# Tail of the last graph: final state, masked residual, layer-norm statistics, normalisation and stores redistributed over ScalarE, VectorE, GpSimd and the sync queue

A Trainium2 kernel in raw Bass, reviewed for correctness before it was run.

## The reference

~~~python
import numpy as np
import jax
import jax.numpy as jnp
def _softmax(x, axis=-1):
    return jax.nn.softmax(x, axis=axis)
def _gelu(x):
    return jax.nn.gelu(x, approximate=True)
def _silu(x):
    return jax.nn.silu(x)
def _sigmoid(x):
    return jax.nn.sigmoid(x)
def _layernorm(x, axis=-1, eps=1e-05):
    m = jnp.mean(x, axis=axis, keepdims=True)
    v = jnp.var(x, axis=axis, keepdims=True)
    return (x - m) / jnp.sqrt(v + eps)
def _scatter_add(tgt, idx, src, axis=0):
    return tgt.at[idx].add(src)
def _segment_sum(src, seg, n):
    return jax.ops.segment_sum(src, seg, n)
kernel_name = 'mk_adj_resnorm_d1_adj_r2_8797a3'
def setup_inputs(seed: int=0):
    np.random.seed(seed)
    _w = jnp.asarray
    def _rec_inputs():
        import jax
        import jax.numpy as jnp
        _gk = jax.random.key(seed)
        x = -0.0002928 + 1 * jax.random.normal(jax.random.fold_in(_gk, 1), (8, 1024, 128), jnp.float32)
        _w = (1.0 + jnp.arange(1024, dtype=jnp.float32)) ** (-0.5)
        _w = _w / _w.mean()
        _pij = jnp.clip(0.0078125 * _w[:, None] * _w[None, :], 0.0, 1.0)
        _a = jax.random.uniform(jax.random.fold_in(_gk, 2), (8, 1024, 1024)) < _pij
        _af = _a.astype(jnp.float32)
        adj = _af
        _nm = jnp.ones((8, 1024), dtype=bool)
        nodemask = jnp.where(_nm, 1.0, 0.0).astype(jnp.float32)
        return (x, adj, nodemask)
    x, adj, nodemask = _rec_inputs()
    def _L0_gnn_setup():
        import jax, jax.numpy as jnp
        import numpy as np
        B, N, C, L = (32, 512, 128, 4)
        def _gru_cell(m, h, w_ih, w_hh, b_ih, b_hh):
            gx = m @ w_ih.T + b_ih
            gh = h @ w_hh.T + b_hh
            xr, xz, xn = jnp.split(gx, 3, axis=-1)
            hr, hz, hn = jnp.split(gh, 3, axis=-1)
            r = jax.nn.sigmoid(xr + hr)
            z = jax.nn.sigmoid(xz + hz)
            n = jnp.tanh(xn + r * hn)
            return (1.0 - z) * n + z * h
        key = jax.random.key(seed)
        ks = jax.random.split(key, 8)
        x = jax.random.normal(ks[0], (B, N, C), dtype=jnp.float32)
        adj = jax.random.randint(ks[1], (B, N, N), 0, 2).astype(jnp.float32)
        mask = jnp.ones((B, N), dtype=jnp.float32)
        s = 1.0 / np.sqrt(C)
        weight = jax.random.uniform(ks[2], (L, C, C), minval=-s, maxval=s, dtype=jnp.float32)
        w_ih = jax.random.uniform(ks[3], (L, 3 * C, C), minval=-s, maxval=s, dtype=jnp.float32)
        w_hh = jax.random.uniform(ks[4], (L, 3 * C, C), minval=-s, maxval=s, dtype=jnp.float32)
        b_ih = jax.random.uniform(ks[5], (L, 3 * C), minval=-s, maxval=s, dtype=jnp.float32)
        b_hh = jax.random.uniform(ks[6], (L, 3 * C), minval=-s, maxval=s, dtype=jnp.float32)
        return {'x': x, 'adj': adj, 'mask': mask, 'weight': weight, 'w_ih': w_ih, 'w_hh': w_hh, 'b_ih': b_ih, 'b_hh': b_hh}
    _L0_gnn_all = _L0_gnn_setup()
    _L0_gnn_in = {k: v for k, v in _L0_gnn_all.items() if k in ('weight', 'w_ih', 'w_hh', 'b_ih', 'b_hh')}
    del _L0_gnn_all
    return {'x': x, 'adj': adj, 'nodemask': nodemask, 'L0_gnn_weight': _L0_gnn_in['weight'], 'L0_gnn_w_ih': _L0_gnn_in['w_ih'], 'L0_gnn_w_hh': _L0_gnn_in['w_hh'], 'L0_gnn_b_ih': _L0_gnn_in['b_ih'], 'L0_gnn_b_hh': _L0_gnn_in['b_hh']}
def reference(x, adj, nodemask, L0_gnn_weight, L0_gnn_w_ih, L0_gnn_w_hh, L0_gnn_b_ih, L0_gnn_b_hh):
    import jax
    import jax.numpy as jnp
    def _L0_gnn_ref(x, adj, mask, weight, w_ih, w_hh, b_ih, b_hh):
        import jax, jax.numpy as jnp
        import numpy as np
        B, N, C, L = (32, 512, 128, 4)
        def _gru_cell(m, h, w_ih, w_hh, b_ih, b_hh):
            gx = m @ w_ih.T + b_ih
            gh = h @ w_hh.T + b_hh
            xr, xz, xn = jnp.split(gx, 3, axis=-1)
            hr, hz, hn = jnp.split(gh, 3, axis=-1)
            r = jax.nn.sigmoid(xr + hr)
            z = jax.nn.sigmoid(xz + hz)
            n = jnp.tanh(xn + r * hn)
            return (1.0 - z) * n + z * h
        h = x
        for i in range(L):
            hw = jnp.einsum('bnc,cd->bnd', h, weight[i])
            m = jnp.einsum('bjn,bjd->bnd', adj, hw)
            h = _gru_cell(m, h, w_ih[i], w_hh[i], b_ih[i], b_hh[i])
        return h * mask[:, :, None]
    x = _layernorm(x + _L0_gnn_ref(x, adj, nodemask, L0_gnn_weight, L0_gnn_w_ih, L0_gnn_w_hh, L0_gnn_b_ih, L0_gnn_b_hh), axis=-1)
    return x
_drawn_inputs = setup_inputs
def setup_inputs(seed=0):
    import zlib
    import numpy as np
    out = dict(_drawn_inputs(seed))
    spreads = {}
    factors = {}
    for name, (base, spread) in spreads.items():
        noise = np.random.default_rng([zlib.crc32(name.encode()), seed]).standard_normal(out[name].shape)
        drawn = base * np.exp(spread * noise) if base else spread * noise
        out[name] = jnp.asarray(drawn.astype(out[name].dtype))
    for name, factor in factors.items():
        out[name] = (out[name] * factor).astype(out[name].dtype)
    return out
~~~

## The kernel before

This version passed the check below.

Parts that the change does not touch are left out, as marked.

~~~python
from contextlib import ExitStack
import concourse.bass as bass
from concourse import mybir
F32 = mybir.dt.float32
F32R = mybir.dt.float32r
I32 = mybir.dt.int32
U16 = mybir.dt.uint16
BF16 = mybir.dt.bfloat16
ALU = mybir.AluOpType
ACT = mybir.ActivationFunctionType
AX = mybir.AxisListType
P = 128
EPS = 1e-5
def gnn_kernel(nc, x, adj, nodemask, weight, w_ih, w_hh, b_ih, b_hh, out):
    B, N, C = x.shape
    L = weight.shape[0]
    NB = N // P
    H = N // 2
    HB = NB // 2
    G = 3
    PAIRS = B // 2
    STEPS = 2 * L
    HS = 2 * STEPS
    HS_IN = HS - 4
    ctx = ExitStack()
    with ctx:
        def sb(name, shape, dt=F32):
            return ctx.enter_context(nc.sbuf_tensor(name, shape, dt))
        def sem(name):
            return ctx.enter_context(nc.semaphore(name))
# ... lines 31 to 64 left out
        p_S = [ctx.enter_context(nc.psum_tensor(f"p_S{h}", [P, H], F32)) for h in range(2)]
        p_r = ctx.enter_context(nc.psum_tensor("p_r", [P, H], F32))
        p_z = ctx.enter_context(nc.psum_tensor("p_z", [P, H], F32))
        p_hn = ctx.enter_context(nc.psum_tensor("p_hn", [P, H], F32))
        p_xn = ctx.enter_context(nc.psum_tensor("p_xn", [P, H], F32))
        p_tr = [ctx.enter_context(nc.psum_tensor(f"p_tr{h}", [P, HB, P], F32)) for h in range(2)]
        p_start = [(p_r, p_z), (p_hn, p_xn), (p_r, p_z), (p_hn, p_xn)]
        p_rows = p_start[L - 1][1][:, G * C:]
        Q = P // 32
        bounce = nc.dram_tensor("bounce", [2, P, H], F32, kind="Internal").ap()
# ... lines 75 to 122 left out
        d_mul = sem("d_mul")
        h_new = sem("h_new")
        h_hi_made = sem("h_hi_made")
        h_split = sem("h_split")
        h_tr = sem("h_tr")
        h_turned = sem("h_turned")
        bounce_out = [sem(f"bounce_out{h}") for h in range(2)]
# ... lines 130 to 132 left out
        nat_split = sem("nat_split")
        y_added = sem("y_added")
        y_stats = sem("y_stats")
        y_aggr = sem("y_aggr")
        var_eps = sem("var_eps")
        rstd_made = sem("rstd_made")
        y_normed = sem("y_normed")
        shift_made = sem("shift_made")
        y0_normed = sem("y0_normed")
        low_red = sem("low_red")
        low_sum = sem("low_sum")
        flag_made = sem("flag_made")
        z_rest = sem("z_rest")
        n_kept = sem("n_kept")
        h_kept = sem("h_kept")
        g_loaded = sem("g_loaded")
        g_xtr = sem("g_xtr")
        g_xT = sem("g_xT")
        g_s = sem("g_s")
        g_s_out = sem("g_s_out")
        g_gates = sem("g_gates")
        g_rz = sem("g_rz")
        g_n = sem("g_n")
        g_dve = sem("g_dve")
# ... lines 157 to 164 left out
        CHAIN = 5
        g_S = x_in[:, 1].rearrange("p a b -> p (a b)")
        adj_v = adj.rearrange("b (j p) n -> b j p n", p=P)
        x_v = x.rearrange("b (j p) c -> b p j c", p=P)
        out_v = out.rearrange("b (j p) c -> b p j c", p=P)
        def pairs(eng, body):
            body(0, True, False)
            with eng.Fori(1, PAIRS - 1) as p:
                body(p, False, False)
            body(PAIRS - 1, False, True)
        def general(eng, body, stores=False):
            eng.wait_ge(flag_made, 1)
            inexact = eng.value_load(flag[0:1, 0:1], min_val=0, max_val=1)
            if stores:
                eng.wait_ge(out_stored[0], 16 * PAIRS)
                eng.wait_ge(out_stored[1], 16 * (PAIRS + 2))
            with eng.If(inexact != 0):
                with eng.Fori(0, B) as b:
                    body(b)
                if stores:
                    eng.wait_ge(out_stored[1], 16 * (PAIRS + 2 + B))
        def half(h):
            return slice(h * H, (h + 1) * H)
        def quarter(n):
            return slice(n * H // 2, (n + 1) * H // 2)
        LAST_BLOCKS = (slice(0, HB), slice(HB, HB + HB // 2), slice(HB + HB // 2, NB))
        def wait_adj(eng, graph, j, shared=False):
            if not shared:
                eng.wait_ge(adj_ready, NB * graph + j + 1)
            elif j % 2:
                eng.wait_ge(odd_ready, HB * graph + j // 2 + 1)
            else:
                eng.wait_ge(adj_ready, NB * graph + j + 2)
        def by_gate(t):
            return t.rearrange("c (p q) -> c q p", q=G)
        def by_block(t):
            return t.rearrange("c (q p) -> c q p", q=G)
        def store_last(eng, n):
            eng.wait_ge(y_normed, B - 1 + n)
            eng.dma_start(out_v[B - 1][:, LAST_BLOCKS[n]], y[:, 1, LAST_BLOCKS[n]]).then_inc(out_stored[1], 16)
        block = ctx.enter_context(nc.Block())
        @block.sync
        def _(sp):
            def load_layer(l):
                sp.dma_start(w_nat[l][:, 0], weight[l]).then_inc(w_in[l], 16)
                sp.dma_start(w_nat[l][:, 1:1 + G], w_ih[l].rearrange("(p q) d -> p q d", p=P)).then_inc(w_in[l], 16)
                sp.dma_start(w_nat[l][:, 1 + G:], w_hh[l].rearrange("(p q) d -> p q d", p=P)).then_inc(w_in[l], 16)
            def load_rows():
                sp.dma_start(bias_rows[0:L * G], b_ih.rearrange("l (q p) -> (l q) p", p=P)).then_inc(rows_in, 16)
# ... lines 214 to 223 left out
            for j in range(NB):
                wait_adj(sp, 0, j, True)
                sp.dma_start(adj_in[:, j], adj_v[1, j]).then_inc(adj_loaded[j], 16)
            def next_adj(p, s, first, last, blocks):
                for j in blocks:
                    if s == 0:
# ... lines 230 to 235 left out
            def store(p, s):
                sp.wait_ge(y_normed, 2 * p + s + 1)
                sp.dma_start(out_v[2 * p + s], y[:, s]).then_inc(out_stored[s], 16)
            def load_y(p, s, first):
                if not first:
                    sp.wait_ge(out_stored[s], 16 * p)
                sp.dma_start(y[:, s], x_v[2 * p + s]).then_inc(y_loaded[s], 16)
            def send_back(p, g, first):
                for h in range(2):
# ... lines 245 to 251 left out
                    elif g == 0:
                        sp.wait_ge(y_added, 4 * (p - 1) + 2 + h + 1)
                    elif g == STEPS - 1:
                        sp.wait_ge(y_added, 4 * p + h + 1)
                    else:
                        sp.wait_ge(nat_split, HS_IN * p + 2 * (g - 1) + h + 1)
# ... lines 258 to 283 left out
                            sp.wait_ge(xnat_lo, 2 * p + s + 1)
                            sp.dma_start(x_in[:, s], x_v[2 * p + 2 + s]).then_inc(x_loaded[s], 16)
                    elif g == STEPS - 2:
                        next_adj(p, 1, first, False, range(0, 2))
                    elif g == STEPS - 1:
                        next_adj(p, 1, first, False, range(2, NB))
            pairs(sp, body)
            sp.wait_ge(y0_normed, 1)
            sp.dma_start(out_v[B - 2], y[:, 0]).then_inc(out_stored[0], 16)
            for n in (0, 2):
                store_last(sp, n)
            def graph(b):
                sp.dma_start(adj_in[:, :, :], adj_v[b].rearrange("j p n -> p j n")).then_inc(g_loaded, 16)
                sp.dma_start(x_in[:, 0], x_v[b]).then_inc(g_loaded, 16)
                sp.wait_ge(out_stored[1], 16 * (PAIRS + 2) + 16 * b)
                sp.dma_start(y[:, 0], x_v[b]).then_inc(g_loaded, 16)
                sp.wait_ge(g_normed, b + 1)
                sp.dma_start(out_v[b], y[:, 0]).then_inc(out_stored[1], 16)
            general(sp, graph, stores=True)
        @block.tensor
        def _(pe):
            pe.wait_ge(ident_made, 1)
            def transpose_weights(l):
                px, ph = p_start[l]
# ... lines 308 to 337 left out
            def transpose_h(p, g, h):
                pe.wait_ge(h_new, HS * p + 2 * g + h + 1)
                for i in range(HB):
                    n0 = h * H + i * P
                    last = nc.tensor.transpose(p_tr[h][:, i, :], hT[:, g % 2, n0:n0 + P], ident[:, :])
                last.then_inc(h_tr, 1)
            def aggregate(p, g, first):
                l, s = divmod(g, 2)
# ... lines 346 to 388 left out
            def product(bank, w, l, q, v, start, stop):
                product_high(bank, w, l, q, v, start)
                return product_low(bank, w, l, q, v, stop)
            def gates(p, g, h, first, between=None):
                l, s = divmod(g, 2)
                k = 2 * g + h
# ... lines 395 to 428 left out
            def transpose_last(p, n):
                pe.wait_ge(h_new, HS * p + 2 * STEPS + n)
                bank = (p_tr[1], p_S[0][:, :].rearrange("p (i c) -> p i c", c=C))[n]
                for i in range(HB // 2):
                    n0 = H + quarter(n).start + i * P
                    last = nc.tensor.transpose(bank[:, i, :], hT[:, 1, n0:n0 + P], ident[:, :])
                last.then_inc(h_tr, 1)
            def last_step(p):
                g = STEPS - 1
# ... lines 438 to 500 left out
        def _(act):
            def copy(dst, src):
                return nc.scalar.activation(dst, src, ACT.Copy)
            act.wait_ge(sums_zero, 1)
            act.wait_ge(ones_made, 1)
            nc.scalar.activation(act_scratch[:, :], ones[:, :], ACT.Sigmoid)
            def split_w_hh(l):
                act.wait_ge(start_tr, l + 1)
                if l == L - 1:
                    act.wait_ge(rows_out, 1)
                copy(by_gate(wh_hi[:, l]), by_block(p_start[l][1][:, 0:G * C]))
            def split_joined(l):
                act.wait_ge(start_joined, l + 1)
                copy(by_gate(wx_hi[:, l]), by_block(p_start[l][0][:, 0:G * C])).then_inc(start_hi, 1)
            def take_adj(p, s, j, first=False):
                act.wait_ge(adj_loaded[j], 16 * (2 * p + s + 1))
                copy(adj_hi[:, s, j], adj_in[:, j]).then_inc(adj_ready, 2 if first else 1)
            def check_adj(p, s, j, first, wrapped):
                act.wait_ge(adj_loaded[j], 16 * (2 * p + s + 1))
                if not (first and s == 1 and j == 0):
                    act.wait_ge(adj_checked, NB * (2 * p + s - 1) + j)
                column = j if wrapped else NB * (2 * p + s) + j
                nc.scalar.activation(low_words[:, :], adj_in[:, j].bitcast(U16)[:, ::2], ACT.Copy,
                                     accum_out=low_sums[:, bass.ds(column, 1)]).then_inc(adj_checked, 1)
            def split_x(p, s, first):
                act.wait_ge(x_loaded[s], 16 * (p + 1))
                if not first:
                    act.wait_ge(s_done, HS * (p - 1) + 2 * (STEPS - 2 + s) + 2)
                copy(nat_hi[:, s], x_in[:, s]).then_inc(xnat_hi, 1)
            def take_xT(p, s):
                for h in range(2):
                    act.wait_ge(x_tr, 4 * p + 2 * s + h + 1)
                    copy(hT_hi[:, s, half(h)], flat(p_tr[h])).then_inc(xT_hi, 1)
            def take_back(p, g, h):
                act.wait_ge(bounce_back[h], 16 * (STEPS * p + g + 1))
                copy(natural(nat_hi, g % 2, h), back[:, h]).then_inc(nat_hi_made, 1)
            def free_turned(p, g, h, first):
                if not (first and g == 0):
                    act.wait_ge(bounce_out[h], 16 * (STEPS * p + g))
            def gate(dst, bank, done, made, func, b, p, k):
                act.wait_ge(done, HS * p + k + 1)
                nc.scalar.activation(dst, bank, func, bias=b).then_inc(made, 1)
            def s_high(p, g, h):
                act.wait_ge(s_done, HS * p + 2 * g + h + 1)
                copy(S_hi[:, h], p_S[h][:, :]).then_inc(s_hi_made, 1)
            def h_high(p, g, h):
                act.wait_ge(h_new, HS * p + 2 * g + h + 1)
                copy(hT_hi[:, g % 2, half(h)], hT[:, g % 2, half(h)]).then_inc(h_hi_made, 1)
            def scale_blocks(s, blocks):
                for j in blocks:
                    last = nc.scalar.activation(y[:, s, j], y[:, s, j], ACT.Identity, bias=shift[:, s, j:j + 1],
                                                scale=rstd[:, s, j:j + 1])
                return last
            def normalise(p, s, blocks):
                act.wait_ge(shift_made, 2 * p + s + 1)
                last = scale_blocks(s, blocks)
                if blocks.stop == NB:
                    last.then_inc(y_normed, 1)
            def normalise_former(blocks):
                last = scale_blocks(0, blocks)
                if blocks.stop == NB:
                    last.then_inc(y0_normed, 1)
            def last_step(p):
                g, l = STEPS - 1, L - 1
                k = 2 * g
                b_r, b_z = bsum[:, G * l:G * l + 1], bsum[:, G * l + 1:G * l + 2]
                b_n = bias[:, 0, G * l + 2:G * l + 3]
                s_high(p, g, 0)
                free_turned(p, g, 0, False)
                gate(r_sb[:, 0], p_r[:, :], r_done, r_act, ACT.Sigmoid, b_r, p, k)
                gate(z_sb[:, 0], p_z[:, :], z_done, z_act, ACT.Sigmoid, b_z, p, k)
                gate(n_sb[:, 0], t_sb[:, 0], t_add, n_act, ACT.Tanh, b_n, p, k)
                s_high(p, g, 1)
                k += 1
                act.wait_ge(shift_made, B - 1)
                normalise_former(range(0, NB // 4))
                free_turned(p, g, 1, False)
                act.wait_ge(r_done, HS * p + k + 1)
                for n in range(2):
                    nc.scalar.activation(r_sb[:, 1, quarter(n)], p_r[:, quarter(n)], ACT.Sigmoid,
                                         bias=b_r).then_inc(r_act, 1)
                gate(z_sb[:, 1], p_z[:, :], z_done, z_act, ACT.Sigmoid, b_z, p, k)
                for n in range(2):
                    act.wait_ge(t_add, HS * p + k + 1 + n)
                    nc.scalar.activation(n_sb[:, 1, quarter(n)], t_sb[:, 1, quarter(n)], ACT.Tanh,
                                         bias=b_n).then_inc(n_act, 1)
            def body(p, first, last):
                checks = [(p, 1, j, first, False) for j in range(NB)]
                checks += [(p + 1, 0, j, False, last) for j in range(NB)]
                for g in range(STEPS):
                    l, s = divmod(g, 2)
                    if last and g == STEPS - 1:
# ... lines 593 to 658 left out
            take_adj(0, 0, 0, True)
            take_xT(0, 0)
            split_joined(0)
            for l in range(1, L):
                take_adj(0, 0, 2 * l, True)
                split_w_hh(l)
                split_joined(l)
            act.wait_ge(rows_out, 2)
            pairs(act, body)
            normalise_former(range(NB // 4, NB))
            store_last(act, 1)
            def graph(b):
                for h in range(2):
                    act.wait_ge(g_xtr, 2 * b + h + 1)
                    copy(hT[:, 0, half(h)], flat(p_tr[h])).then_inc(g_xT, 1)
                for l in range(L):
                    for h in range(2):
                        act.wait_ge(g_s, 2 * L * b + 2 * l + h + 1)
                        copy(g_S[:, half(h)], p_S[h][:, :]).then_inc(g_s_out, 1)
                    for h in range(2):
                        m = 2 * L * b + 2 * l + h
                        act.wait_ge(g_gates, m + 1)
                        nc.scalar.activation(r_sb[:, 0], p_r[:, :], ACT.Sigmoid, bias=bsum[:, G * l:G * l + 1])
                        nc.scalar.activation(z_sb[:, 0], p_z[:, :], ACT.Sigmoid,
                                             bias=bsum[:, G * l + 1:G * l + 2]).then_inc(g_rz, 1)
                        act.wait_ge(g_dve, CHAIN * m + 2)
                        nc.scalar.activation(n_sb[:, 0], t_sb[:, 0], ACT.Tanh,
                                             bias=bias[:, 0, G * l + 2:G * l + 3]).then_inc(g_n, 1)
            general(act, graph)
        @block.vector
        def _(dve):
            def lo(dst, src, hi):
                return nc.vector.tensor_tensor(dst, src, hi.bitcast(F32), ALU.subtract)
            nc.vector.memset(ones[:, :], 1.0).then_inc(ones_made, 1)
            nc.vector.memset(low_sums[:, :], 0.0).then_inc(sums_zero, 1)
# ... lines 694 to 703 left out
            def take_xT(p, s):
                for h in range(2):
                    dve.wait_ge(xT_hi, 4 * p + 2 * s + h + 1)
                    lo(hT_lo[:, s, half(h)], flat(p_tr[h]), hT_hi[:, s, half(h)]).then_inc(xT_done, 1)
            def take_odd(s, j):
                dve.wait_ge(adj_loaded[j], 16 * (s + 1))
                nc.vector.tensor_copy(adj_hi[:, s, j], adj_in[:, j]).then_inc(odd_ready, 1)
            def take_rows():
                nc.vector.tensor_copy(bias[:, :, :].rearrange("p a b -> p (a b)"), p_rows[:, 0:2 * L * G])
                nc.vector.tensor_copy(mask[:, :], p_rows[:, 2 * L * G:2 * L * G + B * NB]).then_inc(rows_out, 1)
            def turn(p, g, h):
                dve.wait_ge(h_new, HS * p + 2 * g + h + 1)
                nc.vector.transpose(turned[:, h].rearrange("p (m j c) -> p m j c", m=Q, j=HB),
                                    hT[:, g % 2, half(h)].rearrange("p (j r m) -> p m j r", j=HB, m=Q)).then_inc(h_turned, 1)
            def take_back(p, g, h):
                dve.wait_ge(nat_hi_made, HS_IN * p + 2 * g + h + 1)
                lo(natural(nat_lo, g % 2, h), back[:, h], natural(nat_hi, g % 2, h)).then_inc(nat_split, 1)
            def residual(p, s, h):
                if h == 0:
                    dve.wait_ge(y_loaded[s], 16 * (p + 1))
                dve.wait_ge(bounce_back[h], 16 * (STEPS * p + STEPS - 2 + s + 1))
                for i in range(HB):
# ... lines 726 to 728 left out
                    last = nc.vector.scalar_tensor_tensor(after, back[:, h, :, i], mask[:, bass.ds(col, 1)], after,
                                                          ALU.mult, ALU.add)
                last.then_inc(y_added, 1)
            def measure(p, s, h):
                dve.wait_ge(y_added, 4 * p + 2 * s + h + 1)
                for i in range(HB):
                    j = h * HB + i
                    last = nc.vector.bn_stats(stats[:, j], y[:, s, j])
                last.then_inc(y_stats, 1)
            def wait_stats(p, s, h):
                dve.wait_ge(y_stats, 4 * p + 2 * s + h + 1)
            def moments(s, h):
                for j in range(h * HB, (h + 1) * HB):
                    last = nc.vector.bn_aggr(mv[:, s, j], stats[:, j])
                if h == 1:
                    last.then_inc(y_aggr, 1)
            def variance_eps(p, s):
                dve.wait_ge(y_aggr, 2 * p + s + 1)
                nc.vector.tensor_scalar(vare[:, s], mv[:, s, :, 1], EPS, None, ALU.add).then_inc(var_eps, 1)
            def graph_moments(p, s):
                for h in range(2):
                    moments(s, h)
                variance_eps(p, s)
            def make_shift(p, s):
                dve.wait_ge(rstd_made, 2 * p + s + 1)
                nc.vector.scalar_tensor_tensor(shift[:, s], mv[:, s, :, 0], -1.0, rstd[:, s], ALU.mult,
                                               ALU.mult).then_inc(shift_made, 1)
            def s_low(p, g, h):
                dve.wait_ge(s_hi_made, HS * p + 2 * g + h + 1)
                lo(S_lo[:, h], p_S[h][:, :], S_hi[:, h]).then_inc(s_split, 1)
            def new_state(p, g, h):
                dve.wait_ge(d_mul, HS * p + 2 * g + h + 1)
                nc.vector.tensor_tensor(hT[:, g % 2, half(h)], n_sb[:, h], t_sb[:, h], ALU.add).then_inc(h_new, 1)
            def h_low(p, g, h):
                dve.wait_ge(h_hi_made, HS_IN * p + 2 * g + h + 1)
                lo(hT_lo[:, g % 2, half(h)], hT[:, g % 2, half(h)], hT_hi[:, g % 2, half(h)]).then_inc(h_split, 1)
            def mask_low():
                dve.wait_ge(adj_checked, B * NB)
                nc.vector.tensor_reduce(lowf[:, :], low_sums[:, :], AX.X, ALU.max).then_inc(low_red, 1)
            def gated(p, k, h, cols, n=0):
                dve.wait_ge(hn_done, HS * p + k + 1)
                dve.wait_ge(r_act, HS * p + k + 1 + n)
                nc.vector.scalar_tensor_tensor(t_sb[:, h, cols], p_hn[:, cols], bias[:, 1, G * L - 1:G * L],
                                               r_sb[:, h, cols], ALU.add, ALU.mult).then_inc(t_mul, 1)
            def candidate(p, k, h, cols, n=0):
                dve.wait_ge(xn_done, HS * p + k + 1)
                dve.wait_ge(t_mul, HS * p + k + 1 + n)
                nc.vector.tensor_tensor(t_sb[:, h, cols], p_xn[:, cols], t_sb[:, h, cols], ALU.add).then_inc(t_add, 1)
            def last_normalise(n):
                dve.wait_ge(rstd_made, B + n)
                for j in range(LAST_BLOCKS[n].start, LAST_BLOCKS[n].stop):
                    last = nc.vector.tensor_scalar(y[:, 1, j], y[:, 1, j], mv[:, 1, j, 0:1], rstd[:, 1, j:j + 1],
                                                   ALU.subtract, ALU.mult)
                last.then_inc(y_normed, 1)
            def last_variance(p, n):
                blocks = LAST_BLOCKS[n]
                dve.wait_ge(y_stats, 4 * p + 2 + n + 1)
                for j in range(blocks.start, blocks.stop):
                    last = nc.vector.bn_aggr(mv[:, 1, j], stats[:, j])
                last.then_inc(y_aggr, 1)
                dve.wait_ge(y_aggr, 2 * p + 1 + n + 1)
                nc.vector.tensor_scalar(vare[:, 1, blocks], mv[:, 1, blocks, 1], EPS, None, ALU.add).then_inc(var_eps, 1)
            def last_half_residual(p):
                dve.wait_ge(y_loaded[1], 16 * (p + 1))
                dve.wait_ge(h_tr, 1)
                for j in range(HB):
                    last = nc.vector.scalar_tensor_tensor(y[:, 1, j], p_tr[0][:, j, :], mask[:, (B - 1) * NB + j:(B - 1) * NB + j + 1],
                                                          y[:, 1, j], ALU.mult, ALU.add)
                last.then_inc(y_added, 1)
            def last_residual(p, n):
                bank = (p_tr[1], p_S[0][:, :].rearrange("p (i c) -> p i c", c=C))[n]
                dve.wait_ge(h_tr, 2 + n)
                for i in range(HB // 2):
                    j = LAST_BLOCKS[1 + n].start + i
                    last = nc.vector.scalar_tensor_tensor(y[:, 1, j], bank[:, i, :], mask[:, (B - 1) * NB + j:(B - 1) * NB + j + 1],
                                                          y[:, 1, j], ALU.mult, ALU.add)
                last.then_inc(y_added, 1)
            def last_measure(p, n):
                dve.wait_ge(y_added, 4 * p + 3 + n + 1)
                for j in range(LAST_BLOCKS[1 + n].start, LAST_BLOCKS[1 + n].stop):
                    last = nc.vector.bn_stats(stats[:, j], y[:, 1, j])
                last.then_inc(y_stats, 1)
            def last_step(p):
                g = STEPS - 1
                k = 2 * g
                whole = slice(0, H)
                s_low(p, g, 0)
                new_state(p, g - 1, 1)
                turn(p, g - 1, 1)
                residual(p, 0, 0)
                measure(p, 0, 0)
                gated(p, k, 0, whole)
                candidate(p, k, 0, whole)
                wait_stats(p, 0, 0)
                moments(0, 0)
                s_low(p, g, 1)
                new_state(p, g, 0)
                residual(p, 0, 1)
                measure(p, 0, 1)
                wait_stats(p, 0, 1)
                moments(0, 1)
                variance_eps(p, 0)
                make_shift(p, 0)
                last_half_residual(p)
                k += 1
                for n in range(2):
                    gated(p, k, 1, quarter(n), n)
                for n in range(2):
                    candidate(p, k, 1, quarter(n), n)
                dve.wait_ge(z_act, HS * p + k + 1)
                nc.vector.tensor_scalar(r_sb[:, 1], z_sb[:, 1], -1.0, 1.0, ALU.mult, ALU.add).then_inc(z_rest, 1)
                measure(p, 1, 0)
                dve.wait_ge(z_rest, 1)
                for n in range(2):
                    dve.wait_ge(n_act, HS * p + k + 1 + n)
                    nc.vector.tensor_tensor(n_sb[:, 1, quarter(n)], r_sb[:, 1, quarter(n)], n_sb[:, 1, quarter(n)],
                                            ALU.mult).then_inc(n_kept, 1)
                for n in range(2):
                    dve.wait_ge(n_kept, n + 1)
                    dve.wait_ge(h_kept, n + 1)
                    cols = slice(H + quarter(n).start, H + quarter(n).stop)
                    nc.vector.tensor_tensor(hT[:, 1, cols], n_sb[:, 1, quarter(n)], t_sb[:, 0, quarter(n)],
                                            ALU.add).then_inc(h_new, 1)
                last_variance(p, 0)
                last_residual(p, 0)
                last_measure(p, 0)
                last_variance(p, 1)
                last_residual(p, 1)
                last_measure(p, 1)
                last_variance(p, 2)
                for n in range(3):
                    last_normalise(n)
            def body(p, first, last):
                for g in range(STEPS):
                    l, s = divmod(g, 2)
                    if last and g == STEPS - 1:
                        last_step(p)
                        break
                    ended = (p, 0) if g == STEPS - 1 else (p - 1, 1) if g == 0 and not first else None
                    if g:
                        new_state(p, g - 1, 1)
                        turn(p, g - 1, 1)
                    elif not first:
                        new_state(p - 1, STEPS - 1, 1)
                        turn(p - 1, STEPS - 1, 1)
                    if l == 0 and not (first and g == 0):
# ... lines 875 to 893 left out
                    for h in range(2):
# ... lines 895 to 897 left out
                        nc.vector.scalar_tensor_tensor(t_sb[:, h], p_hn[:, :], bias[:, 1, G * l + 2:G * l + 3],
                                                       r_sb[:, h], ALU.add, ALU.mult).then_inc(t_mul, 1)
                        dve.wait_ge(xn_done, HS * p + k + 1)
                        dve.wait_ge(t_mul, HS * p + k + 1)
                        nc.vector.tensor_tensor(t_sb[:, h], p_xn[:, :], t_sb[:, h], ALU.add).then_inc(t_add, 1)
                        if ended and h == 0:
                            residual(*ended, 0)
# ... lines 905 to 945 left out
            dve.wait_ge(rows_out, 1)
            nc.vector.tensor_tensor(bsum[:, :], bias[:, 0], bias[:, 1], ALU.add).then_inc(rows_out, 1)
            pairs(dve, body)
            def graph(b):
                for l in range(L):
                    for h in range(2):
# ... lines 952 to 954 left out
                        nc.vector.scalar_tensor_tensor(t, p_hn[:, :], bias[:, 1, G * l + 2:G * l + 3],
                                                       r_sb[:, 0], ALU.add, ALU.mult).then_inc(g_dve, 1)
                        dve.wait_ge(g_dve, CHAIN * m + 1)
                        nc.vector.tensor_tensor(t, p_xn[:, :], t, ALU.add).then_inc(g_dve, 1)
                        dve.wait_ge(g_n, m + 1)
                        nc.vector.tensor_tensor(t, hT[:, 0, half(h)], n, ALU.subtract).then_inc(g_dve, 1)
                        dve.wait_ge(g_dve, CHAIN * m + 3)
                        nc.vector.tensor_tensor(t, z, t, ALU.mult).then_inc(g_dve, 1)
                        dve.wait_ge(g_dve, CHAIN * m + 4)
                        nc.vector.tensor_tensor(hT[:, 0, half(h)], n, t, ALU.add).then_inc(g_dve, 1)
                    dve.wait_ge(g_tr, L * b + l + 1)
                    for h in range(2):
# ... lines 967 to 984 left out
                dve.wait_ge(g_aggr, b + 1)
                nc.vector.tensor_scalar(vare[:, 0], mv[:, 0, :, 1], EPS, None, ALU.add).then_inc(g_var, 1)
                dve.wait_ge(g_rstd, b + 1)
                for j in range(NB):
# ... lines 989 to 993 left out
        def _(pool):
            nc.gpsimd.memset(ident[:, :], 0.0).then_inc(ident_zero, 1)
            pool.wait_ge(ident_zero, 1)
            nc.gpsimd.affine_select(out=ident[:, :], in_=ident[:, :], compare_op=ALU.not_equal, fill=1.0,
                                    base=0, pattern=[[-1, P]], channel_multiplier=1).then_inc(ident_made, 1)
            nc.gpsimd.memset(mhalf[:, :], -0.5)
            def inverse_deviation(p, s):
                pool.wait_ge(var_eps, 2 * p + s + 1)
                nc.gpsimd.tensor_tensor(rstd[:, s], vare[:, s], mhalf[:, :], ALU.pow).then_inc(rstd_made, 1)
            def body(p, first, last):
                for g in range(STEPS):
                    l, s = divmod(g, 2)
                    if l == 0:
                        for h in range(2):
                            pool.wait_ge(xT_done, 4 * p + 2 * s + h + 1)
                            nc.gpsimd.tensor_tensor(hT[:, s, half(h)], hT_hi[:, s, half(h)].bitcast(F32),
                                                    hT_lo[:, s, half(h)].bitcast(F32), ALU.add).then_inc(xT_whole, 1)
                    for h in range(1 if last and g == STEPS - 1 else 2):
                        k = 2 * g + h
                        if l == 0:
                            pool.wait_ge(xT_whole, 4 * p + k + 1)
                        pool.wait_ge(n_act, HS * p + k + 1)
                        nc.gpsimd.tensor_tensor(t_sb[:, h], hT[:, s, half(h)], n_sb[:, h],
                                                ALU.subtract).then_inc(d_sub, 1)
                        pool.wait_ge(d_sub, HS * p + k + 1)
                        nc.gpsimd.tensor_tensor(t_sb[:, h], z_sb[:, h], t_sb[:, h],
                                                ALU.mult).then_inc(d_mul, 1)
                    if g in (1, 2) and not first:
                        inverse_deviation(p - 1, g - 1)
                    elif g == STEPS - 1 and last:
                        inverse_deviation(p, 0)
            pairs(pool, body)
            pool.wait_ge(z_act, HS * PAIRS)
            pool.wait_ge(h_new, HS * PAIRS - 1)
            for n in range(2):
                cols = slice(H + quarter(n).start, H + quarter(n).stop)
                nc.gpsimd.tensor_tensor(t_sb[:, 0, quarter(n)], z_sb[:, 1, quarter(n)], hT[:, 1, cols],
                                        ALU.mult).then_inc(h_kept, 1)
            for n, blocks in enumerate(LAST_BLOCKS):
                pool.wait_ge(var_eps, B + n)
                nc.gpsimd.tensor_tensor(rstd[:, 1, blocks], vare[:, 1, blocks],
                                        mhalf[:, 0:blocks.stop - blocks.start], ALU.pow).then_inc(rstd_made, 1)
            def graph(b):
                pool.wait_ge(g_var, b + 1)
                nc.gpsimd.tensor_tensor(rstd[:, 0], vare[:, 0], mhalf[:, :], ALU.pow).then_inc(g_rstd, 1)
            general(pool, graph)
_INS = ['x', 'adj', 'nodemask', 'L0_gnn_weight', 'L0_gnn_w_ih', 'L0_gnn_w_hh', 'L0_gnn_b_ih', 'L0_gnn_b_hh']
def kernel(**inputs):
    import numpy as _np
    import concourse.bacc as _bacc
    from concourse import mybir as _mybir
# ... lines 1045 to 1047 left out
    for name in _INS:
        a = _np.ascontiguousarray(inputs[name])
        arrays[f"in_{name}_dram"] = a
        args.append(nc.dram_tensor(f"in_{name}_dram", a.shape, _mybir.dt.from_np(a.dtype), kind="ExternalInput").ap())
    out = nc.dram_tensor("out_0_dram", inputs["x"].shape, _mybir.dt.float32, kind="ExternalOutput").ap()
# ... lines 1053 to 1056 left out
~~~

## The change

The change shortens the serial tail after the last GRU step by moving work off VectorE. GpSimd forms the last first-half state and adds the masked residual for blocks 0–3. ScalarE applies the mask to the turned state and does most of the normalising. VectorE handles the second-half residual and statistics first, then those of the first half. The last graph leaves in two stores, and dedicated `last_*` semaphores carry the hand-offs.

~~~diff
--- before.py
+++ after.py
@@ -143,8 +143,16 @@
         low_sum = sem("low_sum")
         flag_made = sem("flag_made")
         z_rest = sem("z_rest")
         n_kept = sem("n_kept")
+        tr_masked = sem("tr_masked")
+        last_added = sem("last_added")
+        last_stats = sem("last_stats")
+        last_aggr = sem("last_aggr")
+        last_var = sem("last_var")
+        last_rstd = sem("last_rstd")
+        last_shift = sem("last_shift")
+        last_normed = sem("last_normed")
         h_kept = sem("h_kept")
         g_loaded = sem("g_loaded")
         g_xtr = sem("g_xtr")
         g_xT = sem("g_xT")
@@ -176,19 +184,18 @@
             eng.wait_ge(flag_made, 1)
             inexact = eng.value_load(flag[0:1, 0:1], min_val=0, max_val=1)
             if stores:
                 eng.wait_ge(out_stored[0], 16 * PAIRS)
-                eng.wait_ge(out_stored[1], 16 * (PAIRS + 2))
+                eng.wait_ge(out_stored[1], 16 * (PAIRS + 1))
             with eng.If(inexact != 0):
                 with eng.Fori(0, B) as b:
                     body(b)
                 if stores:
-                    eng.wait_ge(out_stored[1], 16 * (PAIRS + 2 + B))
+                    eng.wait_ge(out_stored[1], 16 * (PAIRS + 1 + B))
         def half(h):
             return slice(h * H, (h + 1) * H)
         def quarter(n):
             return slice(n * H // 2, (n + 1) * H // 2)
-        LAST_BLOCKS = (slice(0, HB), slice(HB, HB + HB // 2), slice(HB + HB // 2, NB))
         def wait_adj(eng, graph, j, shared=False):
             if not shared:
                 eng.wait_ge(adj_ready, NB * graph + j + 1)
             elif j % 2:
@@ -198,11 +205,10 @@
         def by_gate(t):
             return t.rearrange("c (p q) -> c q p", q=G)
         def by_block(t):
             return t.rearrange("c (q p) -> c q p", q=G)
-        def store_last(eng, n):
-            eng.wait_ge(y_normed, B - 1 + n)
-            eng.dma_start(out_v[B - 1][:, LAST_BLOCKS[n]], y[:, 1, LAST_BLOCKS[n]]).then_inc(out_stored[1], 16)
+        LAST_ROWS = slice(HB, NB)
+        FORMER_ROWS = slice(0, HB)
         block = ctx.enter_context(nc.Block())
         @block.sync
         def _(sp):
             def load_layer(l):
@@ -289,14 +295,16 @@
                         next_adj(p, 1, first, False, range(2, NB))
             pairs(sp, body)
             sp.wait_ge(y0_normed, 1)
             sp.dma_start(out_v[B - 2], y[:, 0]).then_inc(out_stored[0], 16)
-            for n in (0, 2):
-                store_last(sp, n)
+            sp.wait_ge(last_normed, 1)
+            sp.dma_start(out_v[B - 1][:, LAST_ROWS], y[:, 1, LAST_ROWS]).then_inc(out_stored[1], 16)
+            sp.wait_ge(last_normed, 3)
+            sp.dma_start(out_v[B - 1][:, FORMER_ROWS], y[:, 1, FORMER_ROWS]).then_inc(out_stored[1], 16)
             def graph(b):
                 sp.dma_start(adj_in[:, :, :], adj_v[b].rearrange("j p n -> p j n")).then_inc(g_loaded, 16)
                 sp.dma_start(x_in[:, 0], x_v[b]).then_inc(g_loaded, 16)
-                sp.wait_ge(out_stored[1], 16 * (PAIRS + 2) + 16 * b)
+                sp.wait_ge(out_stored[1], 16 * (PAIRS + 1) + 16 * b)
                 sp.dma_start(y[:, 0], x_v[b]).then_inc(g_loaded, 16)
                 sp.wait_ge(g_normed, b + 1)
                 sp.dma_start(out_v[b], y[:, 0]).then_inc(out_stored[1], 16)
             general(sp, graph, stores=True)
@@ -555,12 +563,15 @@
                 act.wait_ge(shift_made, 2 * p + s + 1)
                 last = scale_blocks(s, blocks)
                 if blocks.stop == NB:
                     last.then_inc(y_normed, 1)
-            def normalise_former(blocks):
-                last = scale_blocks(0, blocks)
-                if blocks.stop == NB:
-                    last.then_inc(y0_normed, 1)
+            def mask_turned(blocks):
+                act.wait_ge(h_tr, 1)
+                for j in blocks:
+                    last = nc.scalar.activation(n_sb[:, 0, j * C:(j + 1) * C], p_tr[0][:, j, :], ACT.Copy,
+                                                scale=mask[:, (B - 1) * NB + j:(B - 1) * NB + j + 1])
+                if blocks.stop == HB:
+                    last.then_inc(tr_masked, 1)
             def last_step(p):
                 g, l = STEPS - 1, L - 1
                 k = 2 * g
                 b_r, b_z = bsum[:, G * l:G * l + 1], bsum[:, G * l + 1:G * l + 2]
@@ -571,16 +582,16 @@
                 gate(z_sb[:, 0], p_z[:, :], z_done, z_act, ACT.Sigmoid, b_z, p, k)
                 gate(n_sb[:, 0], t_sb[:, 0], t_add, n_act, ACT.Tanh, b_n, p, k)
                 s_high(p, g, 1)
                 k += 1
-                act.wait_ge(shift_made, B - 1)
-                normalise_former(range(0, NB // 4))
+                mask_turned(range(0, HB // 2))
                 free_turned(p, g, 1, False)
                 act.wait_ge(r_done, HS * p + k + 1)
                 for n in range(2):
                     nc.scalar.activation(r_sb[:, 1, quarter(n)], p_r[:, quarter(n)], ACT.Sigmoid,
                                          bias=b_r).then_inc(r_act, 1)
                 gate(z_sb[:, 1], p_z[:, :], z_done, z_act, ACT.Sigmoid, b_z, p, k)
+                mask_turned(range(HB // 2, HB))
                 for n in range(2):
                     act.wait_ge(t_add, HS * p + k + 1 + n)
                     nc.scalar.activation(n_sb[:, 1, quarter(n)], t_sb[:, 1, quarter(n)], ACT.Tanh,
                                          bias=b_n).then_inc(n_act, 1)
@@ -664,10 +675,14 @@
                 split_w_hh(l)
                 split_joined(l)
             act.wait_ge(rows_out, 2)
             pairs(act, body)
-            normalise_former(range(NB // 4, NB))
-            store_last(act, 1)
+            act.wait_ge(shift_made, B - 1)
+            scale_blocks(0, range(NB)).then_inc(y0_normed, 1)
+            act.wait_ge(last_shift, 1)
+            scale_blocks(1, range(HB, NB)).then_inc(last_normed, 1)
+            act.wait_ge(last_shift, 2)
+            scale_blocks(1, range(0, HB // 2)).then_inc(last_normed, 1)
             def graph(b):
                 for h in range(2):
                     act.wait_ge(g_xtr, 2 * b + h + 1)
                     copy(hT[:, 0, half(h)], flat(p_tr[h])).then_inc(g_xT, 1)
@@ -773,72 +788,58 @@
             def candidate(p, k, h, cols, n=0):
                 dve.wait_ge(xn_done, HS * p + k + 1)
                 dve.wait_ge(t_mul, HS * p + k + 1 + n)
                 nc.vector.tensor_tensor(t_sb[:, h, cols], p_xn[:, cols], t_sb[:, h, cols], ALU.add).then_inc(t_add, 1)
-            def last_normalise(n):
-                dve.wait_ge(rstd_made, B + n)
-                for j in range(LAST_BLOCKS[n].start, LAST_BLOCKS[n].stop):
-                    last = nc.vector.tensor_scalar(y[:, 1, j], y[:, 1, j], mv[:, 1, j, 0:1], rstd[:, 1, j:j + 1],
-                                                   ALU.subtract, ALU.mult)
-                last.then_inc(y_normed, 1)
-            def last_variance(p, n):
-                blocks = LAST_BLOCKS[n]
-                dve.wait_ge(y_stats, 4 * p + 2 + n + 1)
-                for j in range(blocks.start, blocks.stop):
-                    last = nc.vector.bn_aggr(mv[:, 1, j], stats[:, j])
-                last.then_inc(y_aggr, 1)
-                dve.wait_ge(y_aggr, 2 * p + 1 + n + 1)
-                nc.vector.tensor_scalar(vare[:, 1, blocks], mv[:, 1, blocks, 1], EPS, None, ALU.add).then_inc(var_eps, 1)
-            def last_half_residual(p):
-                dve.wait_ge(y_loaded[1], 16 * (p + 1))
-                dve.wait_ge(h_tr, 1)
-                for j in range(HB):
-                    last = nc.vector.scalar_tensor_tensor(y[:, 1, j], p_tr[0][:, j, :], mask[:, (B - 1) * NB + j:(B - 1) * NB + j + 1],
-                                                          y[:, 1, j], ALU.mult, ALU.add)
-                last.then_inc(y_added, 1)
             def last_residual(p, n):
                 bank = (p_tr[1], p_S[0][:, :].rearrange("p (i c) -> p i c", c=C))[n]
                 dve.wait_ge(h_tr, 2 + n)
                 for i in range(HB // 2):
-                    j = LAST_BLOCKS[1 + n].start + i
+                    j = HB + n * (HB // 2) + i
                     last = nc.vector.scalar_tensor_tensor(y[:, 1, j], bank[:, i, :], mask[:, (B - 1) * NB + j:(B - 1) * NB + j + 1],
                                                           y[:, 1, j], ALU.mult, ALU.add)
                 last.then_inc(y_added, 1)
             def last_measure(p, n):
-                dve.wait_ge(y_added, 4 * p + 3 + n + 1)
-                for j in range(LAST_BLOCKS[1 + n].start, LAST_BLOCKS[1 + n].stop):
+                dve.wait_ge(y_added, 4 * p + 2 + n + 1)
+                for j in range(HB + n * (HB // 2), HB + (n + 1) * (HB // 2)):
                     last = nc.vector.bn_stats(stats[:, j], y[:, 1, j])
-                last.then_inc(y_stats, 1)
+                last.then_inc(last_stats, 1)
+            def last_moments(rows, made):
+                for j in range(rows.start, rows.stop):
+                    last = nc.vector.bn_aggr(mv[:, 1, j], stats[:, j])
+                last.then_inc(last_aggr, 1)
+                dve.wait_ge(last_aggr, made)
+                nc.vector.tensor_scalar(vare[:, 1, rows], mv[:, 1, rows, 1], EPS, None, ALU.add).then_inc(last_var, 1)
+            def make_last_shift(rows, made):
+                dve.wait_ge(last_rstd, made)
+                nc.vector.scalar_tensor_tensor(shift[:, 1, rows], mv[:, 1, rows, 0], -1.0, rstd[:, 1, rows], ALU.mult,
+                                               ALU.mult).then_inc(last_shift, 1)
             def last_step(p):
                 g = STEPS - 1
                 k = 2 * g
                 whole = slice(0, H)
                 s_low(p, g, 0)
                 new_state(p, g - 1, 1)
                 turn(p, g - 1, 1)
+                gated(p, k, 0, whole)
+                candidate(p, k, 0, whole)
                 residual(p, 0, 0)
                 measure(p, 0, 0)
-                gated(p, k, 0, whole)
-                candidate(p, k, 0, whole)
                 wait_stats(p, 0, 0)
                 moments(0, 0)
+                residual(p, 0, 1)
                 s_low(p, g, 1)
-                new_state(p, g, 0)
-                residual(p, 0, 1)
                 measure(p, 0, 1)
                 wait_stats(p, 0, 1)
                 moments(0, 1)
                 variance_eps(p, 0)
-                make_shift(p, 0)
-                last_half_residual(p)
                 k += 1
                 for n in range(2):
                     gated(p, k, 1, quarter(n), n)
                 for n in range(2):
                     candidate(p, k, 1, quarter(n), n)
                 dve.wait_ge(z_act, HS * p + k + 1)
                 nc.vector.tensor_scalar(r_sb[:, 1], z_sb[:, 1], -1.0, 1.0, ALU.mult, ALU.add).then_inc(z_rest, 1)
-                measure(p, 1, 0)
+                make_shift(p, 0)
                 dve.wait_ge(z_rest, 1)
                 for n in range(2):
                     dve.wait_ge(n_act, HS * p + k + 1 + n)
                     nc.vector.tensor_tensor(n_sb[:, 1, quarter(n)], r_sb[:, 1, quarter(n)], n_sb[:, 1, quarter(n)],
@@ -848,17 +849,25 @@
                     dve.wait_ge(h_kept, n + 1)
                     cols = slice(H + quarter(n).start, H + quarter(n).stop)
                     nc.vector.tensor_tensor(hT[:, 1, cols], n_sb[:, 1, quarter(n)], t_sb[:, 0, quarter(n)],
                                             ALU.add).then_inc(h_new, 1)
-                last_variance(p, 0)
-                last_residual(p, 0)
-                last_measure(p, 0)
-                last_variance(p, 1)
-                last_residual(p, 1)
-                last_measure(p, 1)
-                last_variance(p, 2)
-                for n in range(3):
-                    last_normalise(n)
+                for n in range(2):
+                    last_residual(p, n)
+                    last_measure(p, n)
+                dve.wait_ge(last_stats, 2)
+                last_moments(LAST_ROWS, 1)
+                dve.wait_ge(last_added, 1)
+                for j in range(HB):
+                    last = nc.vector.bn_stats(stats[:, j], y[:, 1, j])
+                last.then_inc(last_stats, 1)
+                make_last_shift(LAST_ROWS, 1)
+                dve.wait_ge(last_stats, 3)
+                last_moments(FORMER_ROWS, 2)
+                make_last_shift(FORMER_ROWS, 2)
+                for j in range(HB // 2, HB):
+                    last = nc.vector.tensor_scalar(y[:, 1, j], y[:, 1, j], mv[:, 1, j, 0:1], rstd[:, 1, j:j + 1],
+                                                   ALU.subtract, ALU.mult)
+                last.then_inc(last_normed, 1)
             def body(p, first, last):
                 for g in range(STEPS):
                     l, s = divmod(g, 2)
                     if last and g == STEPS - 1:
@@ -1017,8 +1026,12 @@
                                                 ALU.subtract).then_inc(d_sub, 1)
                         pool.wait_ge(d_sub, HS * p + k + 1)
                         nc.gpsimd.tensor_tensor(t_sb[:, h], z_sb[:, h], t_sb[:, h],
                                                 ALU.mult).then_inc(d_mul, 1)
+                        if last and g == STEPS - 1:
+                            pool.wait_ge(d_mul, HS * p + k + 1)
+                            nc.gpsimd.tensor_tensor(hT[:, s, half(h)], n_sb[:, h], t_sb[:, h],
+                                                    ALU.add).then_inc(h_new, 1)
                     if g in (1, 2) and not first:
                         inverse_deviation(p - 1, g - 1)
                     elif g == STEPS - 1 and last:
                         inverse_deviation(p, 0)
@@ -1028,12 +1041,16 @@
             for n in range(2):
                 cols = slice(H + quarter(n).start, H + quarter(n).stop)
                 nc.gpsimd.tensor_tensor(t_sb[:, 0, quarter(n)], z_sb[:, 1, quarter(n)], hT[:, 1, cols],
                                         ALU.mult).then_inc(h_kept, 1)
-            for n, blocks in enumerate(LAST_BLOCKS):
-                pool.wait_ge(var_eps, B + n)
-                nc.gpsimd.tensor_tensor(rstd[:, 1, blocks], vare[:, 1, blocks],
-                                        mhalf[:, 0:blocks.stop - blocks.start], ALU.pow).then_inc(rstd_made, 1)
+            pool.wait_ge(tr_masked, 1)
+            pool.wait_ge(y_loaded[1], 16 * PAIRS)
+            nc.gpsimd.tensor_tensor(y[:, 1, FORMER_ROWS], y[:, 1, FORMER_ROWS],
+                                    n_sb[:, 0].rearrange("p (j c) -> p j c", c=C), ALU.add).then_inc(last_added, 1)
+            for n, rows in enumerate((LAST_ROWS, FORMER_ROWS)):
+                pool.wait_ge(last_var, n + 1)
+                nc.gpsimd.tensor_tensor(rstd[:, 1, rows], vare[:, 1, rows], mhalf[:, 0:HB],
+                                        ALU.pow).then_inc(last_rstd, 1)
             def graph(b):
                 pool.wait_ge(g_var, b + 1)
                 nc.gpsimd.tensor_tensor(rstd[:, 0], vare[:, 0], mhalf[:, :], ALU.pow).then_inc(g_rstd, 1)
             general(pool, graph)
~~~

## The check

The check is the build for the chip, then a run in the instruction-level simulator with its race detector on. The run must end, and the outputs must be finite and agree with the reference within bounds. The ways it can end:

A. it passes
B. a data race: two accesses to the same memory (SBUF, PSUM or DRAM) that nothing orders, a PSUM bank conflict among them
C. a semaphore race: a wait that different increments can meet, or an increment or clear that is not ordered with a wait and can change what the wait sees
D. deadlock or hang: instructions wait on each other for ever, whether the build finds the cycle, the simulator stops, or the run times out
E. NaN or inf turns up in an output or on the way
F. wrong values: finite, but they differ from the reference by more than the check allows
G. a read of memory that was never written or still holds another tile's data, or an access out of bounds
H. the build refuses the kernel: no space, an operand or instruction that the hardware rules do not allow, or a check of the builder such as low-precision accumulation
I. the chip stops the program with an error

## The review, before the run

Sizes: NB=8, HB=4, H=512, PAIRS=4, STEPS=8, HS=16. The last step is p=3, g=7, s=1.

**y[:, 1], least trust.** `load_y` on the sync queue fills it with x and signals only `y_loaded[1]`.
- The removed `last_half_residual` began with `dve.wait_ge(y_loaded[1], 16 * (p + 1))`. Both later `last_residual` calls relied on that wait through VectorE program order.
- The wait now exists only on GpSimd: `pool.wait_ge(y_loaded[1], 16 * PAIRS)`, before the add on blocks 0–3.
- `last_residual` reads and writes `y[:, 1, j]` for j=4..7 after only `dve.wait_ge(h_tr, 2 + n)`.

Other paths that could order it:
- `h_tr` comes from PE, which waited on `h_new` 64 and 65, VectorE's own increments.
- `h_kept` is raised by GpSimd before it waits on `y_loaded[1]`.
- `last_added` is raised after that wait, but VectorE waits on it only after both `last_residual` calls.
- The visible ScalarE code has no wait on `y_loaded`. `residual(p, 0, ...)` waits on `y_loaded[0]`, and graph (2,1) needs only `y_loaded[1]` ≥ 48, not 64.
- `bounce_back` belongs to other DMAs. The Trainium skill's "DMA: Bandwidth & Descriptors" page says that sharing a queue does not order completions.

The load was probably issued long before, so the values may well be right. Nothing orders the DMA write with VectorE's access, though.

**last_normed, second suspicion.** ScalarE increments it after blocks 4–7 and again after blocks 0–1. VectorE increments it after blocks 2–3.
- SP waits for 1 and then stores `LAST_ROWS`.
- VectorE's increment follows `last_rstd` 2. That chain runs through GpSimd and VectorE and never through ScalarE's first increment.
- So VectorE's increment can also meet `sp.wait_ge(last_normed, 1)`. The wait for 3 is the total and is sound.
- This comes later in the run than `last_residual`.

**h_new across engines: safe.** GpSimd's increment is number 63. It waits on `n_act` 63, which needs `t_add` 63, issued after `new_state(p, 6, 1)` (number 62). VectorE's 64 and 65 wait on `h_kept`, which follows `pool.wait_ge(h_new, 63)`.

**hT[:, 1, 0:512]: safe.** GpSimd's `d_sub` read is closed by its own wait, and the add waits on `d_mul` 63. Earlier VectorE and ScalarE readers precede `t_add` and `n_act` 63.

**n_sb[:, 0] reuse: safe.** ScalarE overwrites it after `h_tr` 1, hence after the PE transpose and after GpSimd's last read at `h_new` 63. GpSimd reads the masked data after `tr_masked`.

**t_sb[:, 0]: safe.** The `h_kept` products follow the wait on `h_new` 63.

**Counts.**
- `y_added` reaches 13 and 14 for graph 6, then 15 and 16; `last_measure` waits for `4p+3+n`.
- `last_stats` reaches 3 and is waited at 2 and 3.
- `last_aggr`, `last_var`, `last_rstd` and `last_shift` each reach 2 from one engine.
- `rstd_made` and `shift_made` reach 7.
- `out_stored[1]` gets 3+2 = PAIRS+1 stores, which matches `general`.

**stats, mv, vare, rstd, shift: safe.** Blocks 4–7 of `stats` are rewritten after the `y_aggr` 7 wait, and blocks 0–3 later still. ScalarE's old reads of `rstd[:, 1]` and `shift[:, 1]` precede `z_act` 64 and `n_act`.

**PSUM: safe.** ScalarE is the only reader of `p_tr[0]`, after all its transposes. VectorE reads `p_tr[1]` and `p_S[0]` after `h_tr` 2 and 3.

**Deadlock: none found.** ScalarE's wait on `h_tr` 1 needs GpSimd's state, which needs the tanh already issued. `s_high(p, g, 1)` precedes that wait, so PE is not starved of the second half. `residual(p, 0, 1)` before `s_low(p, g, 1)` needs only the g=6 bounce, already turned.

**Shapes and numerics: safe.** `n_sb[:, 0]` viewed as `[P, 4, 128]` matches `y[:, 1, 0:4]`. `ACT.Copy` with a per-partition scale is the affine form that ScalarE provides. Identity with shift = -mean·rstd equals the subtract-then-multiply form. Every buffer read has a writer.

Chances: A 0.09, B 0.62, C 0.22, D 0.02, E 0.01, F 0.01, G 0.01, H 0.02, I 0.00.

Forecast: B

## The result

The version failed with a semaphore race.

~~~text
SemaphoreRace: SP (I-744) waits for semaphore $183 last_normed >= 1, which can be met by Activation (I-4655) (incremented it to 1) and also by DVE (I-6036) (incremented it to 2): on hardware the wait may pass after either.
~~~

## The repair

A later version passed the same check. Against the failing version:

~~~diff
--- before.py
+++ after.py
@@ -146,18 +146,19 @@
         n_kept = sem("n_kept")
         tr_masked = sem("tr_masked")
         last_added = sem("last_added")
         last_stats = sem("last_stats")
         last_aggr = sem("last_aggr")
         last_var = sem("last_var")
         last_rstd = sem("last_rstd")
         last_shift = sem("last_shift")
         last_normed = sem("last_normed")
+        middle_normed = sem("middle_normed")
         h_kept = sem("h_kept")
         g_loaded = sem("g_loaded")
         g_xtr = sem("g_xtr")
         g_xT = sem("g_xT")
         g_s = sem("g_s")
         g_s_out = sem("g_s_out")
         g_gates = sem("g_gates")
         g_rz = sem("g_rz")
         g_n = sem("g_n")
@@ -292,19 +293,20 @@
                     elif g == STEPS - 2:
                         next_adj(p, 1, first, False, range(0, 2))
                     elif g == STEPS - 1:
                         next_adj(p, 1, first, False, range(2, NB))
             pairs(sp, body)
             sp.wait_ge(y0_normed, 1)
             sp.dma_start(out_v[B - 2], y[:, 0]).then_inc(out_stored[0], 16)
             sp.wait_ge(last_normed, 1)
             sp.dma_start(out_v[B - 1][:, LAST_ROWS], y[:, 1, LAST_ROWS]).then_inc(out_stored[1], 16)
-            sp.wait_ge(last_normed, 3)
+            sp.wait_ge(last_normed, 2)
+            sp.wait_ge(middle_normed, 1)
             sp.dma_start(out_v[B - 1][:, FORMER_ROWS], y[:, 1, FORMER_ROWS]).then_inc(out_stored[1], 16)
             def graph(b):
                 sp.dma_start(adj_in[:, :, :], adj_v[b].rearrange("j p n -> p j n")).then_inc(g_loaded, 16)
                 sp.dma_start(x_in[:, 0], x_v[b]).then_inc(g_loaded, 16)
                 sp.wait_ge(out_stored[1], 16 * (PAIRS + 1) + 16 * b)
                 sp.dma_start(y[:, 0], x_v[b]).then_inc(g_loaded, 16)
                 sp.wait_ge(g_normed, b + 1)
                 sp.dma_start(out_v[b], y[:, 0]).then_inc(out_stored[1], 16)
             general(sp, graph, stores=True)
@@ -860,19 +862,19 @@
                     last = nc.vector.bn_stats(stats[:, j], y[:, 1, j])
                 last.then_inc(last_stats, 1)
                 make_last_shift(LAST_ROWS, 1)
                 dve.wait_ge(last_stats, 3)
                 last_moments(FORMER_ROWS, 2)
                 make_last_shift(FORMER_ROWS, 2)
                 for j in range(HB // 2, HB):
                     last = nc.vector.tensor_scalar(y[:, 1, j], y[:, 1, j], mv[:, 1, j, 0:1], rstd[:, 1, j:j + 1],
                                                    ALU.subtract, ALU.mult)
-                last.then_inc(last_normed, 1)
+                last.then_inc(middle_normed, 1)
             def body(p, first, last):
                 for g in range(STEPS):
                     l, s = divmod(g, 2)
                     if last and g == STEPS - 1:
                         last_step(p)
                         break
                     ended = (p, 0) if g == STEPS - 1 else (p - 1, 1) if g == 0 and not first else None
                     if g:
                         new_state(p, g - 1, 1)
~~~

## Which parts matter

Each of these was run through the same check:

- only the part of the repair at lines 155 to 155 (from `h_kept = sem("h_kept")`) of the failing version: failed with a semaphore race, as before
- the repair without its part at lines 301 to 301 (from `sp.wait_ge(last_normed, 3)`) of the failing version: deadlocked ("DeadlockException: Deadlock detected! / simulate(): machine quiescent with 5 timeline(s) still parked — deadlock: /   core 0 I-6660: parked on SemWait { wait: SyncWait { sync_type: semaphore, id: 97, ant_name: Some("barrier_Pool_Activation_PE_DVE_SP_release"), wait_mode: sem_ge_imm, wait_value: Some(1), wait_reg: None }, receive_overhead_ns: 4 }")
- the repair without its part at lines 869 to 869 (from `last.then_inc(last_normed, 1)`) of the failing version: failed with a semaphore race, as before

## Why

**The fault.** `last_normed` is one counter raised by two engines, and SP waits on an intermediate value of it. Three increments reach it, one each from:
- ScalarE, after blocks 4–7: `scale_blocks(1, range(HB, NB)).then_inc(last_normed, 1)`;
- ScalarE, after blocks 0–1: `scale_blocks(1, range(0, HB // 2)).then_inc(last_normed, 1)`;
- VectorE, after blocks 2–3: `last.then_inc(last_normed, 1)`.

SP uses `sp.wait_ge(last_normed, 1)` to mean "blocks 4–7 are normalised" and then stores `LAST_ROWS`. The wait can tell only that some increment arrived.

**Why VectorE's increment can come first.** VectorE issues `make_last_shift(LAST_ROWS, 1)`, and its increment of `last_shift` lets ScalarE start on blocks 4–7. VectorE does not wait for that work. It goes on through `last_moments(FORMER_ROWS, 2)`, the GpSimd `last_rstd` step and `make_last_shift(FORMER_ROWS, 2)`, then normalises blocks 2–3 and increments.

Nothing on that path waits for ScalarE's first `last_normed` increment. ScalarE has four activations for blocks 4–7 to run before it raises the semaphore, and its eight for graph 6, which may start once `shift_made` reaches 7, stand before them in its queue.

The simulated order was harmless: the message says Activation "incremented it to 1" and DVE "incremented it to 2". The checker objects because either increment satisfies `>= 1`. The later `sp.wait_ge(last_normed, 3)` is sound, since it needs all three.

In the version before, the three last-graph increments of `y_normed` all came from VectorE, in the order of `for n in range(3): last_normalise(n)`. Splitting the normalisation between engines broke that.

**The repair.** It works as three pieces.
- VectorE's increment moves to `middle_normed`. This removes the race. With it left out, the semaphore race remains.
- SP's second store waits for `last_normed` 2 and `middle_normed` 1. This piece matches the new count. Left out, SP reaches `sp.wait_ge(last_normed, 3)` after the `LAST_ROWS` store, while ScalarE supplies only two increments. That run deadlocked. The printed line shows an instruction parked on a block barrier, which fits SP never arriving, though the SP wait itself is not printed.
- The declaration `middle_normed = sem("middle_normed")` is needed by the other two. Alone it changes nothing: the race stays.

This is a cure. After it, only ScalarE raises `last_normed`, in its own order, so 1 means blocks 4–7 and 2 means blocks 0–1 as well. `middle_normed` 1 means blocks 2–3. The second store still requires all the work on its rows.

**Not involved.** The new GpSimd state and residual adds, `mask_turned`, the statistics chain and the `PAIRS + 1` store counts are unchanged in the passing version. So is `last_residual`, which has no visible wait on VectorE before it for this last load (`y_loaded[1]` at 64).

**Not settled.** The runs do not show what orders the x load into `y[:, 1]` with `last_residual`: lines left out of the listing, or how the detector treats DMAs on one queue. They also do not show whether VectorE would ever win the race in time.

## On a chip

It could do harm: if VectorE's increment landed first, SP could store blocks 4–7 before ScalarE had finished normalising them, and those rows are not stored again by that path, so the output could be wrong without an error. This rests on the code and on the Trainium skill's "Trainium Architecture — The Big Picture", by which engines run in parallel and synchronise only through semaphores; no chip run is shown, so how likely the order is remains unknown.

## The review in hindsight

The review named the exact cause and chose another letter. Its second suspicion says that "VectorE's increment can also meet `sp.wait_ge(last_normed, 1)`", with the right chain through `last_rstd` and the right remark that the wait for 3 is sound. That is the tool's message.

The step that went wrong is "Nothing orders the DMA write with VectorE's access, though." It was stated as settled, while parts of the sync queue's body and of VectorE's loop were not visible, and the passing version keeps `last_residual` as it was. The lines shown could not settle that point, so it deserved the weight of an open question.

The `last_normed` fault needed no unseen line: all three increments, both waits and the path between them are in the diff. The closed, fully visible argument should have outranked the open one. Instead, "This comes later in the run than `last_residual`" ranked C at 0.22 under B at 0.62, which lets run order decide between a proved fault and a supposed one.

## What to carry to other kernels

When work that one engine did in order is split between engines, check every semaphore that counts it, new ones included. For each wait below the total, check that no set of increments without the one it stands for can bring the count to that value. Give each engine its own semaphore, or order the increments, and then recount every wait: here a wait left at 3 after one increment had moved away became a deadlock.
